# A change to a kernel

A Trainium2 kernel in Tile for eight cores. Each change is traced through the code before it is run; then its result is given, and at the end why.

## The inputs

From the reference program:

~~~python
kernel_name = 'mk_seq_postln_d2_jaxref_r8_61ea13'
~~~

The reference program's inputs, by name, type and shape, before any split over the cores:

~~~text
L0_attn_x: bfloat16 [1, 2048, 128]
L0_attn_Wq: bfloat16 [128, 128]
L0_attn_bq: bfloat16 [128]
L0_attn_Wk: bfloat16 [128, 32]
L0_attn_bk: bfloat16 [32]
L0_attn_Wv: bfloat16 [128, 32]
L0_attn_bv: bfloat16 [32]
L0_attn_Wo: bfloat16 [128, 128]
L0_attn_bo: bfloat16 [128]
L0_ffn_w1: bfloat16 [128, 512]
L0_ffn_b1: bfloat16 [512]
L0_ffn_w2: bfloat16 [512, 128]
L0_ffn_b2: bfloat16 [128]
L1_attn_Wq: bfloat16 [128, 128]
L1_attn_Wk: bfloat16 [128, 128]
L1_attn_Wv: bfloat16 [128, 128]
L1_attn_Wo: bfloat16 [128, 128]
L1_attn_bo: bfloat16 [128]
L1_ffn_w1_w: bfloat16 [512, 128]
L1_ffn_w1_s: bfloat16 [512]
L1_ffn_w2_w: bfloat16 [512, 128]
L1_ffn_w2_s: bfloat16 [512]
L1_ffn_h1_w: bfloat16 [512, 512]
L1_ffn_h1_s: bfloat16 [512]
L1_ffn_h2_w: bfloat16 [512, 512]
L1_ffn_h2_s: bfloat16 [512]
L1_ffn_w3_w: bfloat16 [128, 512]
L1_ffn_w3_s: bfloat16 [128]
~~~

## The kernel

This version passes the check below. Parts that the changes do not touch are left out, as marked.

~~~python
import contextlib
import numpy as np
import concourse.bass as bass
from concourse import mybir
BF = mybir.dt.bfloat16
F32 = mybir.dt.float32
ACT = mybir.ActivationFunctionType
ALU = mybir.AluOpType
GROUP = [list(range(8))]
EPS = 1e-5
L_LO = 1e-20
L_HI = 1e20
def input_shard_spec():
    return {}
def _bf16(a):
    import ml_dtypes
    return np.asarray(a, np.float32).astype(ml_dtypes.bfloat16)
def _tables():
    freq = np.exp(-(np.arange(0, 8, 2, dtype=np.float32) / 8) * np.log(np.float32(10000.0))).astype(np.float32)
    fd = np.repeat(freq, 2)
    sg = np.tile(np.array([-1.0, 1.0], np.float32), 4)
    p = np.arange(128)
# ... lines 23 to 51 left out
def kernel(tc, ins, outs):
    nc = tc.nc
    out = outs[0]
    X = ins["L0_attn_x"]
# ... lines 56 to 59 left out
    d_fb = nc.inline_tensor(fb_np, name="c_fb")
    PEng = mybir.EngineType.PE
    AEng = mybir.EngineType.Activation
    DEng = mybir.EngineType.DVE
    PoolEng = mybir.EngineType.Pool
    with tc.sbuf_pool(name="sb", bufs=1) as sb, tc.manual_schedule(engines={PEng, AEng, DEng, PoolEng}), \
            contextlib.ExitStack() as stack:
        pools = {}
        def open_psum(name):
            pools["cm"] = tc.psum_pool(name=name, bufs=1, reuse_waits="tile")
            pools["ps"] = pools["cm"].__enter__()
        def close_psum():
            pools["cm"].__exit__(None, None, None)
        n_tile = [0]
        def T(shape, dt, name=None, tag=None, bufs=None):
            n_tile[0] += 1
            kw = {}
            if tag:
                kw["tag"] = tag
            if bufs:
                kw["bufs"] = bufs
            return pools.get("sb", sb).tile(shape, dt, name=name or f"t{n_tile[0]}", **kw)
        def PS(shape, dt=F32, tag="S"):
            n_tile[0] += 1
            return pools["ps"].tile(shape, dt, name=f"ps{n_tile[0]}", tag=tag, bufs={"S": 2, "F": 6, "T": 2, "B": 2}.get(tag, 1))
        open_psum("ps0")
        xh = [T([128, 8, 128], BF, f"xh{h}") for h in range(2)]
        ident = T([128, 256], BF, "ident")
# ... lines 88 to 92 left out
        core = T([128, 52], F32, "core")
        wo0 = T([128, 128], BF, "wo0")
        bob = T([128, 3, 128], BF, "bob")
        w1 = T([128, 512], BF, "w1")
        w2 = T([128, 4, 128], BF, "w2")
        wq1 = T([128, 128], BF, "wq1")
        wk1 = T([128, 128], BF, "wk1")
        wv1 = T([128, 128], BF, "wv1")
        wo1 = T([128, 128], BF, "wo1")
        tw = {}
# ... lines 103 to 105 left out
        negh = T([128, 1], F32, "negh")
# ... lines 107 to 114 left out
        def xap(h):
            return X[0, 1024 * h:1024 * h + 1024, :].rearrange("(p i) f -> p i f", i=8)
        def row(ap):
            return ap[:].unsqueeze(0)
# ... lines 119 to 128 left out
        def load_h1(j):
            nc.sync.dma_start(out=raw_h1[:, 2 * j:2 * j + 2, :],
                              in_=ins["L1_ffn_h1_w"][256 * j:256 * j + 256, :].rearrange("(c p) i -> p c i", p=128))
# ... lines 132 to 147 left out
        for n, (co, ci) in {"w1": (4, 128), "w2": (4, 128), "h1": (4, 512), "h2": (4, 512), "w3": (1, 512)}.items():
# ... lines 149 to 153 left out
        I = ident[:, 0:128]
        J = ident[:, 128:256]
# ... lines 156 to 158 left out
        def mm(o, l, r, start, stop):
            nc.tensor.matmul(o, l, r, start=start, stop=stop, skip_group_check=True)
        def exact_max():
            with tc.sbuf_pool(name="fb", bufs=1) as fsb:
# ... lines 163 to 167 left out
                THR = fb[:, 256:512].rearrange("p (a b) -> p a b", a=16)
                headm, eye16 = fb[:, 512:528], fb[:, 528:544]
                RN = fb[:, 544:800].rearrange("p (n c) -> p n c", n=16)
# ... lines 171 to 174 left out
                KT = T([128, 16, 128], BF, "fKT")
                QT = T([128, 16, 128], BF, "fQT")
                VN = T([128, 16, 16, 9], BF, "fVN")
# ... lines 178 to 180 left out
                QX = T([128, 16, 128], BF, "fQX")
                MN = T([128, 16, 128], BF, "fMN")
                MT = T([128, 16, 128], BF, "fMT")
# ... lines 184 to 187 left out
                R = T([16, 16, 128], BF, "fR")
                P = T([128, 16, 128], BF, "fP")
# ... lines 190 to 196 left out
                hS = T([128, 4, 128], F32, "fhS")
                def tr(dst, src):
                    n = src.shape[1]
                    pt = PS([128, 1024], BF, tag="B")
                    nc.tensor.transpose(pt[0:n, 0:128], src, I)
                    nc.vector.tensor_copy(dst, pt[0:n, 0:128])
                def rope(dst, src, rn, nh):
                    s3 = src.rearrange("p (h d) -> p h d", d=8)
                    c3 = rn[:, 0:8].unsqueeze(1).to_broadcast([128, nh, 8])
                    n3 = rn[:, 8:16].unsqueeze(1).to_broadcast([128, nh, 8])
                    a3 = tmp["t1"][:, 0:8 * nh].rearrange("p (h d) -> p h d", d=8)
                    b3 = tmp["t2"][:, 0:8 * nh].rearrange("p (h d) -> p h d", d=8)
                    nc.vector.tensor_tensor(a3, s3, c3, op=ALU.mult)
                    nc.vector.tensor_tensor(b3[:, :, 0::2], s3[:, :, 1::2], n3[:, :, 0::2], op=ALU.mult)
                    nc.vector.tensor_tensor(b3[:, :, 1::2], s3[:, :, 0::2], n3[:, :, 1::2], op=ALU.mult)
                    nc.vector.tensor_tensor(dst, a3, b3, op=ALU.add)
                def ln(z, outs_):
                    layernorm(z, "f", outs_)
                def project(layer, n):
                    xr = X32[:, bass.ds(n, 1), :].rearrange("p o f -> p (o f)")
                    nc.vector.tensor_copy(tmp["xb"][:], xr)
# ... lines 218 to 246 left out
                def block(layer, n):
# ... lines 248 to 255 left out
                    for h in range(16):
                        S = PS([128, 4, 512], tag="A")
# ... lines 258 to 266 left out
                    O = PS([128, 16, 9], tag="O")
                    mm(O[:].rearrange("p h d -> p (h d)"), zer[:, 0:128], zer[:, 0:144], True, False)
                    for kb in range(16):
                        S = PS([128, 4, 512], tag="A")
# ... lines 271 to 279 left out
                    nc.vector.tensor_tensor(tmp["at"][:].rearrange("p (h d) -> p h d", d=8), O[:, :, 0:8],
                                            rec[:].unsqueeze(2).to_broadcast([128, 16, 8]), op=ALU.mult)
# ... lines 282 to 290 left out
                    if layer == 0:
                        ph = PS([128, 512], tag="B")
                        for c in range(4):
                            mm(ph[:, 128 * c:128 * c + 128], brow[:, 192 + 128 * c:320 + 128 * c], ones[:], True, False)
                            mm(ph[:, 128 * c:128 * c + 128], w1[:, 128 * c:128 * c + 128], x1T[:], False, True)
                        nc.scalar.activation(hA[:].rearrange("p c q -> p (c q)"), ph[:], ACT.Gelu)
                        last, w_out = hA, w2
                        nc.vector.tensor_tensor(x1[:], x1[:], bob[:, 1, :], op=ALU.add)
                    else:
                        def dense(n_, src):
                            ph_ = PS([128, 4, 128], tag="B")
                            for c in range(4):
                                for k, s_ in enumerate(src):
                                    mm(ph_[:, c, :], WT[n_][:, k, 128 * c:128 * c + 128], s_, k == 0, k == len(src) - 1)
                            return ph_
                        def act(dst, ph_, n_, func):
                            for c in range(4):
                                nc.scalar.activation(dst[:, c, :], ph_[:, c, :], func, scale=scf[n_][:, c:c + 1])
                        act(hS, dense("w1", [x1T[:]]), "w1", ACT.Silu)
                        nc.vector.tensor_tensor(hA[:], dense("w2", [x1T[:]])[:], hS[:], op=ALU.mult)
                        act(hB, dense("h1", [hA[:, k, :] for k in range(4)]), "h1", ACT.Gelu)
                        act(hA, dense("h2", [hB[:, k, :] for k in range(4)]), "h2", ACT.Gelu)
                        last, w_out = hA, WT["w3"]
                    py = PS([128, 512], tag="B")
                    for c in range(4):
                        mm(py[:, 0:128], last[:, c, :], w_out[:, c, :], c == 0, c == 3)
                    nc.vector.tensor_tensor(z[:], py[:, 0:128], x1[:], op=ALU.add)
                    if layer == 0:
                        ln(z[:], [xr])
                    else:
                        ln(z[:], [tmp["yb"][:]])
                        nc.sync.dma_start(out=out[0, bass.ds(n * 128, 128), :], in_=tmp["yb"][:])
# ... lines 323 to 334 left out
        nc.gpsimd.memset(Pseg[4][:], 0.0)
        nc.gpsimd.tensor_copy(mask[:], core[:, 36:52])
        def pool_late():
            for c in (3, 5, 2, 1):
                nc.gpsimd.memset(Pseg[c][:], 0.0)
            for t in range(2):
                nc.gpsimd.tensor_tensor(xown[t][:], xh[t][:, bass.ds(pid_p, 1), :].rearrange("p o q -> p (o q)"),
                                        bob[:, 0, :], op=ALU.add)
            nc.gpsimd.memset(V1[:, :, :, 8], 1.0)
            for n, (raw, sc, co, ci) in tw.items():
                nc.gpsimd.dma_start(out=sc[:], in_=ins[f"L1_ffn_{n}_s"][:].rearrange("(c p) -> p c", p=128),
                                    allow_slow_non_contiguous=True)
        xown = [T([128, 128], F32, f"xown{t}") for t in range(2)]
        xTo = [T([128, 128], BF, f"xTo{t}") for t in range(2)]
        Qx = {}
        avail = set()
        def blockcols(src, kbr):
            return src[:, kbr].rearrange("p r c -> p (r c)")
        def perm(ap):
            return ap.rearrange("p (s u d) -> p u s d", s=4, u=4)
        class L0:
            def __init__(self, h, pro):
                self.h, self.pro = h, pro
            def two(self, tags, dt):
                if self.pro:
                    return [PS([128, 1024], dt, tag=t)[:, 0:512] for t in tags]
                pt = PS([128, 1024], dt, tag="M")
                return [pt[:, 0:512], pt[:, 512:1024]]
            def evac(self, j, dst, src):
                if self.pro and j == 0:
                    nc.scalar.activation(dst, src, ACT.Copy)
                else:
                    nc.vector.tensor_copy(dst, src)
            def xt(self):
                h = self.h
                pt = self.two(("X0", "X1"), BF)
                for i in range(8):
                    o = 128 * (i % 4)
                    nc.tensor.transpose(pt[i // 4][:, o:o + 128], xh[h][:, i, :], J)
                for j in range(2):
                    self.evac(j, xT[h][:, :, 4 * j:4 * j + 4, :], pt[j].rearrange("p (i k c) -> p k i c", i=4, k=8))
            def own(self):
                h = self.h
                nc.vector.tensor_copy(xTo[h][:].rearrange("p (k c) -> p k c", c=16),
                                      xT[h][:, :, bass.ds(pid_v, 1), :].rearrange("p k o c -> p k (o c)"))
            def kvbias(self):
                pk = PS([128, 512], tag="KV" if self.pro else "M")
                self.pkv = pk[:].rearrange("p (k n) -> p k n", k=8)
                mm(self.pkv, ones[:], brow[:, 0:64].unsqueeze(1).to_broadcast([128, 8, 64]), True, False)
            def kv(self):
                for k in range(7, -1, -1):
                    mm(self.pkv[:, k, :], blockcols(xT[self.h], 7 - k), wkv[:], False, k == 0)
# ... lines 387 to 402 left out
            def vcopy(self):
                h = self.h
                self.evac(0, V0[:, 8 * h:8 * h + 8, :, 0:8], self.pkv[:, :, 32:64].rearrange("p k (g d) -> p k g d", g=4))
            def kt(self):
                pt = self.two(("KA", "KB"), BF)
                for k in range(8):
                    o = 128 * (k % 4)
                    nc.tensor.transpose(pt[k // 4][:, o:o + 128], self.krr[:, k].rearrange("p c d -> p (c d)"), I)
                v = KT0[self.h][:].rearrange("p i q -> p (i q)")
                for j in range(2):
                    self.evac(j, v[:, 512 * j:512 * j + 512], pt[j])
            def q(self):
                h = self.h
                self.pq = PS([128, 512], tag="Q" if self.pro else "M")[:, 0:128]
                mm(self.pq, ones[:], perm(brow[:, 64:192]), True, False)
                mm(self.pq, xTo[h][:], perm(wq0[:]), False, True)
# ... lines 419 to 436 left out
            def qt(self):
                pt = PS([128, 1024], BF, tag="QT" if self.pro else "M")
                nc.tensor.transpose(pt[:, 0:128], self.qr[:], I)
                make_qx((0, self.h), pt[:, 0:128])
        def make_qx(key, pq, act=False):
            q = T([128, 4, 128], BF, f"Qx{key}")
            n = 2 if act else 4
            nc.vector.tensor_tensor(q[:, 0:n], pq.unsqueeze(1).to_broadcast([128, n, 128]),
                                    maskcol[:, 0:n].unsqueeze(2).to_broadcast([128, n, 128]), op=ALU.mult)
            for s in range(n, 4):
                nc.scalar.activation(q[:, s], pq, ACT.Copy, scale=maskcol[:, s:s + 1])
            Qx[key] = q
            avail.add(("Q",) + key)
        Obank = {}
        def banks_for(t):
            d = 8 * t
            units = [[(kb, 128)] for kb in range(d // 2)]
            units += [[(d + 4, 64)], [(d + 3, 80), (d + 5, 48)], [(d + 2, 96), (d + 6, 32)],
                      [(d + 1, 112), (d + 7, 16)], [(d, 128)]]
            units += [[(kb, 128)] for kb in range(d // 2, d)]
            return [(u, g) for u in units for g in range(4)]
        def chunked(banks):
            n = len(banks)
            cuts = list(range(0, n, 3))
            if n % 3 == 1:
                cuts = list(range(0, n - 4, 3)) + [n - 4, n - 2]
            cuts.append(n)
            return [banks[i:j] for i, j in zip(cuts, cuts[1:])]
        class Chunk:
            def __init__(self, layer, t, banks, first, KT, kmap, V):
                self.layer, self.t, self.banks, self.first = layer, t, banks, first
                self.KT, self.kmap, self.V = KT, kmap, V
                runs = []
                for b, (u, g) in enumerate(banks):
                    if runs and (runs[-1][0] == u or (runs[-1][0][0][1] == 128 and u[0][1] == 128)):
                        runs[-1][2] = b + 1
                    else:
                        runs.append([u, b, b + 1])
                self.runs = runs
                cols = sum(4 * w for u, g in banks for kb, w in u)
                n_exp = sum(len(r_[0]) if r_[0][0][1] != 128 else 1 for r_ in runs)
                self.t_exp = cols / 1200 + 0.051 * n_exp
                self.t_s = 0.59 if n_exp == 1 else 0.72
                self.t_pv = [0.027 * 4 * len(u) for u, g in banks]
            def scores(self):
                self.S = PS([128, 3, 512])
                q = Qx[(self.layer, self.t)]
                for j in range(2):
                    for b, (u, g) in enumerate(self.banks):
                        if j < len(u):
                            kb, w = u[j]
                            off = 0 if j == 0 else 4 * u[0][1]
                            mm(self.S[:, b, off:off + 4 * w], self.kmap(self.KT, kb)[32 * g:32 * g + 32, :],
                               q[32 * g:32 * g + 32, :, 0:w], True, True)
# ... lines 491 to 511 left out
            def masks(self):
                d = 8 * self.t
                for u, b0, b1 in self.runs:
                    if u[0][1] == 128:
                        bs = [b for b in range(b0, b1) if self.banks[b][0][0][0] == d]
                        if bs:
                            v = self.P[:, bs[0]:bs[-1] + 1, :].rearrange("p b (s q) -> p b s q", s=4)[:, :, :, 112:128]
                            n = len(bs)
                            nc.vector.tensor_tensor(v, v, mask[:].unsqueeze(1).unsqueeze(1).to_broadcast([128, n, 4, 16]),
                                                    op=ALU.mult)
                    else:
                        g0, g1 = self.banks[b0][1], self.banks[b1 - 1][1] + 1
                        for kb, w in u:
                            v = Pseg[kb % 8][:, g0:g1, :, w - 16:w]
                            nc.vector.tensor_tensor(
                                v, v, mask[:].unsqueeze(1).unsqueeze(1).to_broadcast([128, g1 - g0, 4, 16]), op=ALU.mult)
            def pv(self, mid=lambda b: None):
                if self.first and self.t == 0:
                    Obank[self.layer] = PS([128, 2, 16, 9], tag="O")
                    mm(Obank[self.layer][:].rearrange("p a b c -> p (a b c)"), zer[:, 0:128], zer[:], True, False)
                O = Obank[self.layer]
                for b, (u, g) in enumerate(self.banks):
                    for j, (kb, w) in enumerate(u):
                        for s in range(4):
                            h = 4 * s + g if self.layer == 0 else 4 * g + s
                            hv = s if self.layer == 0 else h
                            mm(O[:, self.t, h, :], self.src[(b, j)][:, s, :], self.V[:, kb, hv, :], False, False)
                    mid(b)
        def chunks_of(layer, t, KT, kmap, V):
            return [Chunk(layer, t, bk, i == 0, KT, kmap, V) for i, bk in enumerate(chunked(banks_for(t)))]
        def layernorm(z, tag, outs_):
            st = T([128, 6], F32, tag="st" + tag, bufs=2)
            mv = T([128, 2], F32, tag="mv" + tag, bufs=2)
            ve = T([128, 1], F32, tag="ve" + tag, bufs=2)
            rs = T([128, 1], F32, tag="rs" + tag, bufs=2)
            nc.vector.bn_stats(st[:], z)
            nc.vector.bn_aggr(mv[:], st[:])
            nc.vector.tensor_scalar(ve[:], mv[:, 1:2], EPS, None, op0=ALU.add)
            nc.gpsimd.tensor_tensor(rs[:], ve[:], negh[:], op=ALU.pow)
            for o in outs_:
                nc.vector.tensor_scalar(o, z, mv[:, 0:1], rs[:], op0=ALU.subtract, op1=ALU.mult)
# ... lines 553 to 556 left out
        okall = T([128, 8, 16], BF, "okall")
        cc1 = {}
        every = [T([128, 8, 128], BF, f"every{t}") for t in range(2)]
        def attn_out(layer, t, wo, resid):
            O = Obank[layer]
            rec = T([128, 16], F32, tag="rec", bufs=2)
            at = T([128, 16, 8], BF, tag="at", bufs=2)
            nc.vector.reciprocal(rec[:], O[:, t, :, 8])
            nc.vector.tensor_tensor(at[:], O[:, t, :, 0:8], rec[:].unsqueeze(2).to_broadcast([128, 16, 8]), op=ALU.mult)
            yield 0, 0.85, 0
            pt = PS([128, 1024], BF, tag="M")
            nc.tensor.transpose(pt[:, 0:128], at[:].rearrange("p h d -> p (h d)"), J)
            aT = T([128, 128], BF, tag="aT", bufs=2)
            nc.vector.tensor_copy(aT[:], pt[:, 0:128])
            yield 0.11, 0.6, 0.6
            py = PS([128, 512], tag="M")
            mm(py[:, 0:128], aT[:], wo[:], True, True)
            z = T([128, 128], F32, tag="z", bufs=2)
            nc.vector.tensor_tensor(z[:], py[:, 0:128], resid, op=ALU.add)
            zt[(layer, t)] = z
            recs[(layer, t)] = rec
        def flags(layer, t):
            rec = recs[(layer, t)]
            ol = T([128, 16], F32, tag="ol", bufs=2)
            nc.gpsimd.tensor_scalar(ol[:], rec[:], 1.0 / L_HI, 1.0 / L_LO, op0=ALU.max, op1=ALU.min)
            nc.gpsimd.tensor_tensor(okf[:, 2 * layer + t, :], ol[:], rec[:], op=ALU.subtract)
        x2 = [T([128, 128], F32, f"x2{t}") for t in range(2)]
        x2T = [T([128, 128], BF, f"x2T{t}") for t in range(2)]
        def transposed(src, perm, dst):
            pt = PS([128, 1024], BF, tag="M")
            nc.tensor.transpose(pt[:, 0:128], src, perm)
            nc.vector.tensor_copy(dst, pt[:, 0:128])
# ... lines 589 to 629 left out
        def l1_kv(h):
# ... lines 631 to 633 left out
            for half in (1, 0):
# ... lines 635 to 637 left out
                nc.vector.tensor_copy(KT1[h][:, 4 * half:4 * half + 4, :], pk[:].rearrange("p (k q) -> p k q", k=4))
                yield 0.43, 0, 0.95
            avail.add(("K", 1, h))
            for half in range(2):
                pv = PS([128, 512], tag="M")
                for k in range(4):
                    mm(pv[:, 128 * k:128 * k + 128], blockcols(xb, 7 - (4 * half + k)), wv1[:], True, True)
                k0 = 8 * h + 4 * half
                nc.vector.tensor_copy(V1[:, k0:k0 + 4, :, 0:8], pv[:].rearrange("p (k h d) -> p k h d", k=4, h=16))
                yield 0.43, 0, 0.95
            avail.add(("V", 1, h))
        WT = {}
        scf = {}
        def weights(names):
            for n in names:
                raw, sc, co, ci = tw[n]
                sw = raw
                if n in ("w2", "w3"):
                    scw = T([128, co], F32, f"scf_{n}")
                    nc.gpsimd.tensor_copy(scw[:], sc[:])
                    sw = T([128, co, ci], BF, f"sw_{n}")
                    for c in range(co):
                        nc.vector.tensor_scalar(sw[:, c, :], raw[:, c, :], scw[:, c:c + 1], None, op0=ALU.mult)
                    yield 0, 1.0, 0
                nk = ci // 128
                wt = WT[n] if n == "h1" else T([128, nk, co * 128], BF, f"wt_{n}")
                WT[n] = wt
                blocks = [(k, c) for k in range(nk) for c in range(co) if n != "h1" or c >= 2]
                for i in range(0, len(blocks), 2):
                    pt = PS([128, 1024], BF, tag="M")
                    for j, (k, c) in enumerate(blocks[i:i + 2]):
                        nc.tensor.transpose(pt[:, j * 128:j * 128 + 128], sw[:, c, 128 * k:128 * k + 128], I)
                    k, c = blocks[i]
                    dst = wt[:].rearrange("p k o -> p (k o)")[:, (k * co + c) * 128:(k * co + c) * 128 + 256]
                    nc.vector.tensor_copy(dst, pt[:, 0:256])
                    yield 0.22, 0, 0.55
        def kmap0(KT, kb):
            return KT[kb // 8][:, kb % 8, :]
        def kmap1(KT, kb):
            return KT[kb // 8][:, 7 - kb % 8, :]
        x3 = [T([128, 128], F32, f"x3{t}") for t in range(2)]
        x3T = T([128, 256], BF, "x3T")
        def l1_post(t):
            yield from attn_out(1, t, wo1, x2[t][:])
            z = zt[(1, t)]
            x3b = T([128, 128], BF, tag="x1b", bufs=2)
            layernorm(z[:], "", [x3b[:], x3[t][:]])
            flags(1, t)
            if t == 1:
                warm(16)
            yield 0.11, 2.4, 0.6
            transposed(x3b[:], I, x3T[:, 128 * t:128 * t + 128])
        def run(gen):
            for _ in gen:
                pass
        tasks = []
        clk = {"pe": 0.0, "act": 0.0, "m": 0.0}
        def add(gen, prio, delay=0.0):
            tasks.append({"g": gen, "p": prio, "ready": clk["pe"] + delay, "held": False})
            tasks.sort(key=lambda t_: t_["p"])
        def step(t_):
            clk["pe"] = max(clk["pe"], t_["ready"])
            try:
                r_ = next(t_["g"])
# ... lines 702 to 721 left out
        def advance(slot, room=1e9, force=False):
            for _ in range(3):
                best = None
                for t_ in tasks:
                    if t_["held"]:
                        if slot == "a":
                            best = t_
                            break
                        continue
                    if not force and (t_["ready"] > clk["pe"] + 0.05 or clk["m"] > clk["pe"] + 0.05):
                        continue
                    if clk["m"] > 1e8:
                        continue
                    if t_["p"] >= 2 and not force and room < clk.get("floor", -0.6):
                        continue
                    best = t_
                    break
                if best is None:
                    return
                if force and clk["m"] < 1e8:
                    clk["pe"] = max(clk["pe"], clk["m"])
                p0 = clk["pe"]
                step(best)
                room -= clk["pe"] - p0
                if force:
                    return
        def half1():
            B = L0(1, False)
# ... lines 750 to 767 left out
        if True:
            A = L0(0, True)
# ... lines 770 to 774 left out
            def h1_half(j, tag):
                pt = PS([128, 1024], BF, tag=tag)
                for k in range(4):
                    for c in range(2):
                        o = (2 * k + c) * 128
                        nc.tensor.transpose(pt[:, o:o + 128], raw_h1[:, 2 * j + c, 128 * k:128 * k + 128], I)
                dst = WT["h1"][:, :, 256 * j:256 * j + 256]
                src = pt[:].rearrange("p (k o) -> p k o", k=4)
                nc.vector.tensor_copy(dst, src)
            WT["h1"] = T([128, 4, 512], BF, "wt_h1")
            A.qrope()
            A.krope()
            A.vcopy()
            A.qt()
            A.kt()
            h1_half(0, "W0")
            pool_late()
            for n in ("w1", "h1", "h2"):
                scf[n] = T([128, 4], F32, f"scf_{n}")
                nc.gpsimd.tensor_copy(scf[n][:], tw[n][1][:])
            close_psum()
            open_psum("ps1")
            avail |= {("K", 0, 0), ("V", 0, 0)}
            runs = [(0, 0, KT0, kmap0, V0), (0, 1, KT0, kmap0, V0), (1, 0, KT1, kmap1, V1), (1, 1, KT1, kmap1, V1)]
            clist = []
            for k, r_ in enumerate(runs):
                for c_ in chunks_of(*r_):
                    c_.run = k
                    clist.append(c_)
            def need(keys):
                k = 0
                while not keys <= avail:
                    advance("a", force=True)
                    k += 1
                    assert k < 200, (keys, avail)
            def emit_scores(i):
                c_ = clist[i]
                keys = {("Q", c_.layer, c_.t)}
                for u, g in c_.banks:
                    for kb, w in u:
                        keys.add(("K", c_.layer, kb // 8))
                need(keys)
                c_.scores()
                st = max(clk["pe"], clist[i - 2].end + 0.2 if i > 1 else 0) + 0.11
                clk["pe"] = st + c_.t_s
                c_.s_ready = clk["pe"] + 0.3
# ... lines 821 to 824 left out
            for i, c_ in enumerate(clist):
# ... lines 826 to 837 left out
                if prev:
                    need({("V", prev.layer, kb // 8) for u, g in prev.banks for kb, w in u})
                    clk["pe"] += 0.11
                    def mid(b_):
                        clk["pe"] += prev.t_pv[b_]
                        left[0] -= prev.t_pv[b_]
                        advance("m", lim - clk["pe"] - left[0])
                    prev.pv(mid)
                    if prev.run < c_.run:
                        if c_.run == 1:
                            def after0():
                                yield from l0_post(0)
                                yield from l1_kv(0)
                            add(after0(), 1)
                            add(weights(["w1", "w2", "h1", "h2", "w3"]), 2)
                        elif c_.run == 2:
                            def after1():
                                yield from l0_post(1)
                                yield from l1_kv(1)
                            add(after1(), 1)
                        else:
                            add(l1_post(0), 1.5)
                        advance("b")
            clist[-1].pv()
            clk["pe"] += 1
            while tasks:
                advance("a", force=True)
            last_post = l1_post(1)
            wtile = PS([128, 3, 512])
            def warm(n):
                for _ in range(n):
                    mm(wtile[:, 0, 0:128], wo1[:], wo0[:], True, True)
            for n_warm in (6, 3, 3, 3):
                warm(n_warm)
                if next(last_post, None) is None:
                    break
        close_psum()
        open_psum("ps2")
        def bank():
            return PS([128, 2, 256], tag="F")
        def linear4(wt, src):
            pr = [bank(), bank()]
            for kk in range(2):
                for c in range(4):
                    for k in (2 * kk, 2 * kk + 1):
                        mm(pr[c // 2][:, c % 2, :], wt[:, k, 128 * c:128 * c + 128], src[k],
                           k == 0 and c % 2 == 0, k == 3)
            return pr
        def act4(pr, n, func, dt=BF):
            res = []
            for c in range(4):
                o = T([128, 256], dt, f"{n}_act{c}")
                nc.scalar.activation(o[:], pr[c // 2][:, c % 2, :], func, scale=scf[n][:, c:c + 1])
                res.append(o)
            return res
        u1, u2 = [bank(), bank()], [bank(), bank()]
        for i in range(2):
            for u_, n in ((u1, "w1"), (u2, "w2")):
                for c in (2 * i, 2 * i + 1):
                    mm(u_[i][:, c % 2, :], WT[n][:, 0, 128 * c:128 * c + 128], x3T[:], True, True)
        ha = [T([128, 256], BF, f"ha{i}") for i in range(4)]
        sil = act4(u1, "w1", ACT.Silu, F32)
        for c in range(4):
            nc.vector.tensor_tensor(ha[c][:], u2[c // 2][:, c % 2, :], sil[c][:], op=ALU.mult)
        hb = act4(linear4(WT["h1"], [h_[:] for h_ in ha]), "h1", ACT.Gelu)
        hc = act4(linear4(WT["h2"], [h_[:] for h_ in hb]), "h2", ACT.Gelu)
        cc = cc1["cc"]
        ok4 = T([128, 4, 16], BF, "ok4")
        nc.vector.tensor_scalar(ok4[:], okf[:], 0.0, None, op0=ALU.is_equal)
        nc.vector.tensor_reduce(okb[:], ok4[:].rearrange("p a h -> p h a"), axis=mybir.AxisListType.X, op=ALU.min)
        ok_inc = cc.remote_dma_broadcast_einops(okall[:], okb[:], remote_sem=cc.sems[2], repeat="R p f -> S p R f")
        cc.wait_inc(cc.sems[2], ok_inc, acquire=[okall[:]])
        z3 = [T([128, 128], F32, f"z3{t}") for t in range(2)]
        mv3 = T([128, 2, 2], F32, "mv3")
        ve3 = T([128, 2], F32, "ve3")
        rs3 = T([128, 2], F32, "rs3")
        py = [PS([128, 512], tag="T") for t in range(2)]
        for t in range(2):
            for k in range(4):
                mm(py[t][:, 0:128], hc[k][:, 128 * t:128 * t + 128], WT["w3"][:, k, :], k == 0, k == 3)
        yb = [T([128, 128], BF, f"yb{t}") for t in range(2)]
        incs = []
        def stats(t):
            st = T([128, 6], F32, f"st3{t}")
            nc.vector.bn_stats(st[:], z3[t][:])
            nc.vector.bn_aggr(mv3[:, t, :], st[:])
            nc.vector.tensor_scalar(ve3[:, t:t + 1], mv3[:, t, 1:2], EPS, None, op0=ALU.add)
            nc.gpsimd.tensor_tensor(rs3[:, t:t + 1], ve3[:, t:t + 1], negh[:], op=ALU.pow)
        for t in range(2):
            nc.vector.tensor_tensor(z3[t][:], py[t][:, 0:128], x3[t][:], op=ALU.add)
            stats(t)
        for t in range(2):
            nc.vector.tensor_scalar(yb[t][:], z3[t][:], mv3[:, t, 0:1], rs3[:, t:t + 1], op0=ALU.subtract, op1=ALU.mult)
            incs.append(cc.remote_dma_broadcast_einops(every[t][:], yb[t][:], remote_sem=cc.sems[t], repeat="R p f -> S p R f"))
        for t in range(2):
            cc.wait_inc(cc.sems[t], incs[t], acquire=[every[t][:]])
            eng = (nc.sync, nc.scalar)[t]
            eng.dma_start(out=out[0, 1024 * t:1024 * t + 1024, :].rearrange("(j r) f -> j r f", r=8), in_=every[t][:])
        cc1["cm"].__exit__(None, None, None)
        oki = T([1, 1], mybir.dt.int32, "oki")
        okc = T([128, 1], BF, "okc")
        one = T([128, 1], BF, "one")
        nc.vector.memset(one[:], 1.0)
        with nc.allow_low_precision("counts up to 128 are exact in bf16"):
            nc.vector.tensor_reduce(okc[:], okall[:].rearrange("p r f -> p (r f)"), axis=mybir.AxisListType.X, op=ALU.add)
        okp = PS([128, 512], tag="T")
        mm(okp[0:1, 0:1], okc[:], one[:], True, True)
        nc.vector.tensor_copy(oki[:], okp[0:1, 0:1])
        n_ok = nc.values_load(oki[0:1, 0:1], min_val=0, max_val=16384,
                              skip_runtime_bounds_check_because="a count of 16384 zeros and ones")
        close_psum()
        with tc.If(n_ok < 16384):
            exact_max()
~~~

## The check

Each version is built for the chip and then run in the instruction-level simulator with its race detector on. The run must end, and the outputs must be finite and agree with the reference within bounds. A version can fail by a data race, a semaphore race, a deadlock, NaN or inf, wrong values, a read of memory that it has not written, or a refusal by the build. The simulator fills memory that was never written with NaN and refuses most reads of bytes that still belong to an earlier tile. Tile gives a tile its slot at its first write; tiles of one tag take their slots in the order in which the code first writes them, while other ready work may be reordered; a deadlock over slots is found when the kernel is built.

## Change 1, to the kernel above

~~~diff
--- before.py
+++ after.py
@@ -68,6 +68,9 @@
         def open_psum(name):
             pools["cm"] = tc.psum_pool(name=name, bufs=1, reuse_waits="tile")
             pools["ps"] = pools["cm"].__enter__()
+        def open_o():
+            pools["cmO"] = tc.psum_pool(name="psO", bufs=1, reuse_waits="tile")
+            pools["O"] = pools["cmO"].__enter__()
         def close_psum():
             pools["cm"].__exit__(None, None, None)
         n_tile = [0]
@@ -81,7 +84,7 @@
             return pools.get("sb", sb).tile(shape, dt, name=name or f"t{n_tile[0]}", **kw)
         def PS(shape, dt=F32, tag="S"):
             n_tile[0] += 1
-            return pools["ps"].tile(shape, dt, name=f"ps{n_tile[0]}", tag=tag, bufs={"S": 2, "F": 6, "T": 2, "B": 2}.get(tag, 1))
+            return pools["ps"].tile(shape, dt, name=f"ps{n_tile[0]}", tag=tag, bufs={"S": 2, "B": 2}.get(tag, 1))
         open_psum("ps0")
         xh = [T([128, 8, 128], BF, f"xh{h}") for h in range(2)]
         ident = T([128, 256], BF, "ident")
@@ -305,7 +308,8 @@
                             return ph_
                         def act(dst, ph_, n_, func):
                             for c in range(4):
-                                nc.scalar.activation(dst[:, c, :], ph_[:, c, :], func, scale=scf[n_][:, c:c + 1])
+                                nc.scalar.activation(dst[:, c, :], ph_[:, c, :], func,
+                                                     scale={"w1": 2.0, "h1": scf["h1"][:, c:c + 1], "h2": 1.0}[n_])
                         act(hS, dense("w1", [x1T[:]]), "w1", ACT.Silu)
                         nc.vector.tensor_tensor(hA[:], dense("w2", [x1T[:]])[:], hS[:], op=ALU.mult)
                         act(hB, dense("h1", [hA[:, k, :] for k in range(4)]), "h1", ACT.Gelu)
@@ -344,9 +348,18 @@
             for n, (raw, sc, co, ci) in tw.items():
                 nc.gpsimd.dma_start(out=sc[:], in_=ins[f"L1_ffn_{n}_s"][:].rearrange("(c p) -> p c", p=128),
                                     allow_slow_non_contiguous=True)
+            for n in ("h1", "w1", "w2", "w3", "h2"):
+                raw, sc, co, ci = tw[n]
+                scf[n] = T([128, co], F32, f"scf_{n}")
+                nc.gpsimd.tensor_scalar(scf[n][:], sc[:], 0.5 if n == "w1" else 1.0, None, op0=ALU.mult)
+                if n != "h1":
+                    for c in range(co):
+                        nc.gpsimd.tensor_scalar(raw[:, c, :], raw[:, c, :], scf[n][:, c:c + 1], None, op0=ALU.mult)
         xown = [T([128, 128], F32, f"xown{t}") for t in range(2)]
         xTo = [T([128, 128], BF, f"xTo{t}") for t in range(2)]
         Qx = {}
+        WT = {}
+        scf = {}
         avail = set()
         def blockcols(src, kbr):
             return src[:, kbr].rearrange("p r c -> p (r c)")
@@ -527,7 +540,7 @@
                                 v, v, mask[:].unsqueeze(1).unsqueeze(1).to_broadcast([128, g1 - g0, 4, 16]), op=ALU.mult)
             def pv(self, mid=lambda b: None):
                 if self.first and self.t == 0:
-                    Obank[self.layer] = PS([128, 2, 16, 9], tag="O")
+                    Obank[self.layer] = pools["O"].tile([128, 2, 16, 9], F32, name=f"O{self.layer}", tag="O", bufs=1)
                     mm(Obank[self.layer][:].rearrange("p a b c -> p (a b c)"), zer[:, 0:128], zer[:], True, False)
                 O = Obank[self.layer]
                 for b, (u, g) in enumerate(self.banks):
@@ -646,19 +659,9 @@
                 nc.vector.tensor_copy(V1[:, k0:k0 + 4, :, 0:8], pv[:].rearrange("p (k h d) -> p k h d", k=4, h=16))
                 yield 0.43, 0, 0.95
             avail.add(("V", 1, h))
-        WT = {}
-        scf = {}
         def weights(names):
             for n in names:
                 raw, sc, co, ci = tw[n]
-                sw = raw
-                if n in ("w2", "w3"):
-                    scw = T([128, co], F32, f"scf_{n}")
-                    nc.gpsimd.tensor_copy(scw[:], sc[:])
-                    sw = T([128, co, ci], BF, f"sw_{n}")
-                    for c in range(co):
-                        nc.vector.tensor_scalar(sw[:, c, :], raw[:, c, :], scw[:, c:c + 1], None, op0=ALU.mult)
-                    yield 0, 1.0, 0
                 nk = ci // 128
                 wt = WT[n] if n == "h1" else T([128, nk, co * 128], BF, f"wt_{n}")
                 WT[n] = wt
@@ -666,7 +669,7 @@
                 for i in range(0, len(blocks), 2):
                     pt = PS([128, 1024], BF, tag="M")
                     for j, (k, c) in enumerate(blocks[i:i + 2]):
-                        nc.tensor.transpose(pt[:, j * 128:j * 128 + 128], sw[:, c, 128 * k:128 * k + 128], I)
+                        nc.tensor.transpose(pt[:, j * 128:j * 128 + 128], raw[:, c, 128 * k:128 * k + 128], I)
                     k, c = blocks[i]
                     dst = wt[:].rearrange("p k o -> p (k o)")[:, (k * co + c) * 128:(k * co + c) * 128 + 256]
                     nc.vector.tensor_copy(dst, pt[:, 0:256])
@@ -676,17 +679,15 @@
         def kmap1(KT, kb):
             return KT[kb // 8][:, 7 - kb % 8, :]
         x3 = [T([128, 128], F32, f"x3{t}") for t in range(2)]
-        x3T = T([128, 256], BF, "x3T")
+        x3T = [T([128, 128], BF, f"x3T{t}") for t in range(2)]
         def l1_post(t):
             yield from attn_out(1, t, wo1, x2[t][:])
             z = zt[(1, t)]
             x3b = T([128, 128], BF, tag="x1b", bufs=2)
             layernorm(z[:], "", [x3b[:], x3[t][:]])
             flags(1, t)
-            if t == 1:
-                warm(16)
             yield 0.11, 2.4, 0.6
-            transposed(x3b[:], I, x3T[:, 128 * t:128 * t + 128])
+            transposed(x3b[:], I, x3T[t][:])
         def run(gen):
             for _ in gen:
                 pass
@@ -789,10 +790,8 @@
             A.kt()
             h1_half(0, "W0")
             pool_late()
-            for n in ("w1", "h1", "h2"):
-                scf[n] = T([128, 4], F32, f"scf_{n}")
-                nc.gpsimd.tensor_copy(scf[n][:], tw[n][1][:])
             close_psum()
+            open_o()
             open_psum("ps1")
             avail |= {("K", 0, 0), ("V", 0, 0)}
             runs = [(0, 0, KT0, kmap0, V0), (0, 1, KT0, kmap0, V0), (1, 0, KT1, kmap1, V1), (1, 1, KT1, kmap1, V1)]
@@ -858,93 +857,136 @@
                         else:
                             add(l1_post(0), 1.5)
                         advance("b")
-            clist[-1].pv()
-            clk["pe"] += 1
             while tasks:
                 advance("a", force=True)
-            last_post = l1_post(1)
-            wtile = PS([128, 3, 512])
+            close_psum()
+            open_psum("ps2")
+            def bank(tag):
+                return PS([128, 4, 128], tag=tag)
+            class F1:
+                def __init__(self, t):
+                    self.t = t
+                    self.ha = {}
+                def u(self):
+                    self.u1, self.u2 = bank("A0"), bank("A1")
+                    for u_, n in ((self.u1, "w1"), (self.u2, "w2")):
+                        for c in range(4):
+                            mm(u_[:, c, :], WT[n][:, 0, 128 * c:128 * c + 128], x3T[self.t][:], c == 0, True)
+                def tanh(self, n):
+                    self.th = T([128, 4, 128], F32, f"th{self.t}")
+                    for i in range(0, 4, n):
+                        nc.scalar.activation(self.th[:, i:i + n, :], self.u1[:, i:i + n, :], ACT.Tanh)
+                def gate(self, i):
+                    r = slice(2 * i, 2 * i + 2)
+                    sl = T([128, 2, 128], F32, f"sl{self.t}{i}")
+                    nc.vector.scalar_tensor_tensor(sl[:], self.th[:, r, :], 1.0, self.u1[:, r, :], op0=ALU.add, op1=ALU.mult)
+                    self.ha[i] = T([128, 2, 128], BF, f"ha{self.t}{i}")
+                    nc.vector.tensor_tensor(self.ha[i][:], self.u2[:, r, :], sl[:], op=ALU.mult)
+                def lin(self, n, kk, src):
+                    if kk == 0:
+                        tags = ("A2", "A3") if n == "h1" else ("A4", "A5")
+                        self.b = [PS([128, 2, 256], tag=g)[:, :, 0:128] for g in tags]
+                        order = [(k, c) for k in range(2) for c in range(4)]
+                    else:
+                        order = [(k, c) for c in range(4) for k in (2, 3)]
+                    for k, c in order:
+                        mm(self.b[c // 2][:, c % 2, :], WT[n][:, k, 128 * c:128 * c + 128], src[k],
+                           k == 0 and c % 2 == 0, k == 3)
+                def a1(self):
+                    return [self.ha[k // 2][:, k % 2, :] for k in range(4)]
+                def h1(self, kk):
+                    self.lin("h1", kk, self.a1())
+                def g1(self):
+                    self.hb = [T([128, 128], BF, f"hb{self.t}{c}") for c in range(4)]
+                    for c in range(4):
+                        nc.scalar.activation(self.hb[c][:], self.b[c // 2][:, c % 2, :], ACT.Gelu,
+                                             scale=scf["h1"][:, c:c + 1])
+                def h2(self, kk):
+                    self.lin("h2", kk, [h_[:] for h_ in self.hb])
+                def g2(self):
+                    self.hc = [T([128, 2, 128], BF, f"hc{self.t}{c}") for c in range(2)]
+                    for i in range(2):
+                        nc.scalar.activation(self.hc[i][:], self.b[i][:], ACT.Gelu)
+                def w3(self):
+                    self.py = bank("A0" if self.t == 0 else "A1")
+                    for k in range(4):
+                        mm(self.py[:, 0, :], self.hc[k // 2][:, k % 2, :], WT["w3"][:, k, :], k == 0, k == 3)
+            f0, f1 = F1(0), F1(1)
+            post = l1_post(1)
+            wtile = bank("A5")
             def warm(n):
                 for _ in range(n):
-                    mm(wtile[:, 0, 0:128], wo1[:], wo0[:], True, True)
-            for n_warm in (6, 3, 3, 3):
-                warm(n_warm)
-                if next(last_post, None) is None:
-                    break
-        close_psum()
-        open_psum("ps2")
-        def bank():
-            return PS([128, 2, 256], tag="F")
-        def linear4(wt, src):
-            pr = [bank(), bank()]
-            for kk in range(2):
-                for c in range(4):
-                    for k in (2 * kk, 2 * kk + 1):
-                        mm(pr[c // 2][:, c % 2, :], wt[:, k, 128 * c:128 * c + 128], src[k],
-                           k == 0 and c % 2 == 0, k == 3)
-            return pr
-        def act4(pr, n, func, dt=BF):
-            res = []
-            for c in range(4):
-                o = T([128, 256], dt, f"{n}_act{c}")
-                nc.scalar.activation(o[:], pr[c // 2][:, c % 2, :], func, scale=scf[n][:, c:c + 1])
-                res.append(o)
-            return res
-        u1, u2 = [bank(), bank()], [bank(), bank()]
-        for i in range(2):
-            for u_, n in ((u1, "w1"), (u2, "w2")):
-                for c in (2 * i, 2 * i + 1):
-                    mm(u_[i][:, c % 2, :], WT[n][:, 0, 128 * c:128 * c + 128], x3T[:], True, True)
-        ha = [T([128, 256], BF, f"ha{i}") for i in range(4)]
-        sil = act4(u1, "w1", ACT.Silu, F32)
-        for c in range(4):
-            nc.vector.tensor_tensor(ha[c][:], u2[c // 2][:, c % 2, :], sil[c][:], op=ALU.mult)
-        hb = act4(linear4(WT["h1"], [h_[:] for h_ in ha]), "h1", ACT.Gelu)
-        hc = act4(linear4(WT["h2"], [h_[:] for h_ in hb]), "h2", ACT.Gelu)
+                    mm(wtile[:, 0, :], wo1[:], wo0[:], True, True)
+            f0.u()
+            f0.tanh(4)
+            clist[-1].pv()
+            warm(6)
+            next(post)
+            f0.gate(0)
+            next(post)
+            f0.gate(1)
+            warm(3)
+            next(post)
+            f0.h1(0)
+            f0.h1(1)
+            f0.g1()
+            warm(4)
+            next(post, None)
+            f0.h2(0)
+            f1.u()
+            f1.tanh(2)
+            f1.gate(0)
+            f1.gate(1)
+            f0.h2(1)
+            f0.g2()
+            f1.h1(0)
+            f1.h1(1)
+            f1.g1()
         cc = cc1["cc"]
         ok4 = T([128, 4, 16], BF, "ok4")
         nc.vector.tensor_scalar(ok4[:], okf[:], 0.0, None, op0=ALU.is_equal)
         nc.vector.tensor_reduce(okb[:], ok4[:].rearrange("p a h -> p h a"), axis=mybir.AxisListType.X, op=ALU.min)
         ok_inc = cc.remote_dma_broadcast_einops(okall[:], okb[:], remote_sem=cc.sems[2], repeat="R p f -> S p R f")
         cc.wait_inc(cc.sems[2], ok_inc, acquire=[okall[:]])
-        z3 = [T([128, 128], F32, f"z3{t}") for t in range(2)]
-        mv3 = T([128, 2, 2], F32, "mv3")
-        ve3 = T([128, 2], F32, "ve3")
-        rs3 = T([128, 2], F32, "rs3")
-        py = [PS([128, 512], tag="T") for t in range(2)]
-        for t in range(2):
-            for k in range(4):
-                mm(py[t][:, 0:128], hc[k][:, 128 * t:128 * t + 128], WT["w3"][:, k, :], k == 0, k == 3)
+        oki = T([1, 1], mybir.dt.int32, "oki")
+        okc = T([128, 1], BF, "okc")
+        one = T([128, 1], BF, "one")
+        nc.vector.memset(one[:], 1.0)
         yb = [T([128, 128], BF, f"yb{t}") for t in range(2)]
         incs = []
-        def stats(t):
+        def finish(t, py):
+            z3 = T([128, 128], F32, f"z3{t}")
             st = T([128, 6], F32, f"st3{t}")
-            nc.vector.bn_stats(st[:], z3[t][:])
-            nc.vector.bn_aggr(mv3[:, t, :], st[:])
-            nc.vector.tensor_scalar(ve3[:, t:t + 1], mv3[:, t, 1:2], EPS, None, op0=ALU.add)
-            nc.gpsimd.tensor_tensor(rs3[:, t:t + 1], ve3[:, t:t + 1], negh[:], op=ALU.pow)
-        for t in range(2):
-            nc.vector.tensor_tensor(z3[t][:], py[t][:, 0:128], x3[t][:], op=ALU.add)
-            stats(t)
-        for t in range(2):
-            nc.vector.tensor_scalar(yb[t][:], z3[t][:], mv3[:, t, 0:1], rs3[:, t:t + 1], op0=ALU.subtract, op1=ALU.mult)
+            mv = T([128, 2], F32, f"mv3{t}")
+            ve = T([128, 1], F32, f"ve3{t}")
+            rs = T([128, 1], F32, f"rs3{t}")
+            nc.vector.tensor_tensor(z3[:], py, x3[t][:], op=ALU.add)
+            nc.vector.bn_stats(st[:], z3[:])
+            nc.vector.bn_aggr(mv[:], st[:])
+            nc.vector.tensor_scalar(ve[:], mv[:, 1:2], EPS, None, op0=ALU.add)
+            nc.gpsimd.tensor_tensor(rs[:], ve[:], negh[:], op=ALU.pow)
+            nc.vector.tensor_scalar(yb[t][:], z3[:], mv[:, 0:1], rs[:], op0=ALU.subtract, op1=ALU.mult)
             incs.append(cc.remote_dma_broadcast_einops(every[t][:], yb[t][:], remote_sem=cc.sems[t], repeat="R p f -> S p R f"))
+        f0.w3()
+        finish(0, f0.py[:, 0, :])
+        f1.h2(0)
+        f1.h2(1)
+        f1.g2()
+        f1.w3()
+        with nc.allow_low_precision("counts up to 128 are exact in bf16"):
+            nc.vector.tensor_reduce(okc[:], okall[:].rearrange("p r f -> p (r f)"), axis=mybir.AxisListType.X, op=ALU.add)
+        okp = PS([128, 512], tag="M")
+        mm(okp[0:1, 0:1], okc[:], one[:], True, True)
+        nc.vector.tensor_copy(oki[:], okp[0:1, 0:1])
+        finish(1, f1.py[:, 0, :])
         for t in range(2):
             cc.wait_inc(cc.sems[t], incs[t], acquire=[every[t][:]])
             eng = (nc.sync, nc.scalar)[t]
             eng.dma_start(out=out[0, 1024 * t:1024 * t + 1024, :].rearrange("(j r) f -> j r f", r=8), in_=every[t][:])
         cc1["cm"].__exit__(None, None, None)
-        oki = T([1, 1], mybir.dt.int32, "oki")
-        okc = T([128, 1], BF, "okc")
-        one = T([128, 1], BF, "one")
-        nc.vector.memset(one[:], 1.0)
-        with nc.allow_low_precision("counts up to 128 are exact in bf16"):
-            nc.vector.tensor_reduce(okc[:], okall[:].rearrange("p r f -> p (r f)"), axis=mybir.AxisListType.X, op=ALU.add)
-        okp = PS([128, 512], tag="T")
-        mm(okp[0:1, 0:1], okc[:], one[:], True, True)
-        nc.vector.tensor_copy(oki[:], okp[0:1, 0:1])
         n_ok = nc.values_load(oki[0:1, 0:1], min_val=0, max_val=16384,
                               skip_runtime_bounds_check_because="a count of 16384 zeros and ones")
         close_psum()
+        pools["cmO"].__exit__(None, None, None)
         with tc.If(n_ok < 16384):
             exact_max()
~~~

### Trace

1. The diff, hunk by hunk.
 - `open_o` adds a second PSUM pool, `psO`.
 - `PS` loses the buffer counts for "F" and "T".
 - The fallback's `act` takes constant scales for "w1" and "h2".
 - `pool_late` makes all `scf` tiles and scales the raw w1, w2, w3 and h2 in place on GpSimd.
 - `WT` and `scf` are created earlier.
 - `O` tiles come from `psO`.
 - `weights` transposes `raw` directly.
 - `x3T` becomes two tiles, and `warm(16)` goes from `l1_post`.
 - `open_o()` runs between `ps0` and `ps1`.
 - The tail becomes class `F1` with tags A0 to A5 and M in `ps2`. The last `pv` moves after the task drain and into `ps2`. `finish` replaces `stats`, and `okp` moves to tag M.

2. Does PSUM fit? In `ps1`, S is [128,3,512] fp32, 3 banks with 2 buffers, so 6. M takes 1 and O in `psO` 1, so 8 of 8. In `ps2`, `bank` is 4·128·4 = 2048 bytes, one bank. The [128,2,256] tile is one bank too. A0 to A5 make 6, M one, O one: 8. The exits are nested: `ps1` closes, `ps2` opens and closes, then `cmO`. The fallback's printed tags A (4 banks), O (1) and B (2) come after `pools["cmO"].__exit__`, so 7 fit.

3. Can the O slot deadlock? O1's first write waits for O0's readers in `l0_post(1)`. That is the same one-buffer tag with the same positions in the chunk loop, since only the pool changed. Layer 1's O must now outlive `ps1`, and it does, because `psO` stays open until after `n_ok`.

4. Does moving `clist[-1].pv()` past `close_psum()` lose something? It reads `self.src` (the exponentials in SBUF), `V` and O. The old code called it straight after the loop, so exp and masks for the last chunk are emitted within the loop. Its S tile has all its accessors before the close. The matmuls use `False, False` on O, whose bits were set by the start matmul with `zer`. By the Trainium skill's PSUM page a start clears only its own bank, and none of A0 to A5 or M is O's bank. The accumulation survives.

5. Are the weights and `x3T[0]` ready at `f0.u()`? `while tasks: advance("a", force=True)` empties `weights` and `l1_post(0)`. The latter was added when `c_.run` reached 3, and it ends with `transposed(..., x3T[t][:])`. Every operand of `f0.u` therefore has an earlier writer.

6. Generator count for `post`: `attn_out` yields twice and `l1_post` once. The three plain `next(post)` calls land on those yields, and `next(post, None)` runs the transpose into `x3T[1]`. `f1.u()` follows it. No StopIteration escapes.

7. Tag order, first trip to last.
 - A0 holds f0.u1, f1.u1, f0.py. f0.u1's last reader is `f0.gate(1)`, before `f1.u`; f1.u1's last is `f1.gate(1)`, before `f0.w3`.
 - A1 holds f0.u2, f1.u2, f1.py, and closes likewise.
 - A2 and A3 hold f0's h1, read by `f0.g1`, then f1's h1.
 - A4 and A5 hold f0's h2, read by `f0.g2`, then f1's h2.
 - A5 first holds `wtile`. Its warm calls (6, 3, 4) all precede `f0.h2(0)`, so no accessor follows its successor's first write.
 - M holds pt, py and pt of `post`, then `okp`.
 In each tag the old tile's last accessor is written before the new tile's first write, so the ordered queues meet no slot cycle.

8. Written bits in `u`: start is `c == 0`. It clears the whole bank, and c = 1, 2, 3 find clear bits and overwrite. In `lin`, pass 0 runs (0,0) start, (0,1) overwrite, (0,2) start in the other bank, (0,3) overwrite, then k = 1 adds. Pass 1 adds k = 2 and 3 for each c. `f0.h2(0)` and `f0.h2(1)` are separated by `f1.u`, which writes A0 and A1 only. `self.b` is replaced only after `g1` has been issued. The sums are complete.

9. Bank conflicts: `f1.tanh(2)` reads A0 in two ScalarE halves, and `f1.gate(0)` reads A0 on VectorE, needing only the first half. Could the second half meet the gate? ScalarE and VectorE reads of one bank do collide on the chip. Both halves are traced before the gate, on one tile; Tile orders a same-bank pair of two engines within a tensor. `g1` and `g2` read after their matmuls, under the same rule.

10. Operands: `scalar_tensor_tensor(sl, th, 1.0, u1)` has one PSUM input, and `tensor_tensor(ha, u2, sl)` has one. GpSimd's new instructions touch `sc`, `raw` and `scf` in SBUF only. `rs` and `ve` are in SBUF too. PSUM outputs are fp32 matmuls or bf16 transposes.

11. Arithmetic: w1 rows carry s/2, so u1 = sx/2 and (tanh(u1)+1)·u1 is silu(sx). w2, w3 and h2 carry s per output row, since `raw[:, c, :]` has row 128c+p on partition p and `sc` is loaded as `(c p) -> p c`. `g2` rightly has no scale, and `g1` uses `scf["h1"]` with h1 unscaled. In the fallback, `2.0` restores sx for Silu and `1.0` suits h2. The extra bf16 rounding on w1 and h2 is of the size w2 and w3 already had.

12. Is `raw` loaded before `pool_late` scales it? The loads stand in left-out lines (132 to 153 in part), so the exact call is unseen. The scale DMAs precede the scaling within `pool_late`, and Tile orders a later in-place write after an earlier traced load. `raw_h1`, which `h1_half` transposes earlier, is not altered. `weights` runs after `pool_late`, so its transposes read scaled data. `scf` and `WT` exist before the call, though after the definition of `pool_late`; a closure resolves at call time.

13. Shapes: `hc[i]` is [128,2,128], matching `self.b[i]`, a 0:128 view of two 256 columns. `w3` reads `hc[k//2][:, k%2, :]` against `WT["w3"][:, k, :]`, matching channels 0 to 511. `finish` takes a [128,128] view and `x3[t]`.

14. Semaphores: `sems[2]` still has one broadcast and one wait, ahead of both yb broadcasts. `sems[0]` and `sems[1]` keep one broadcast and one wait each, and `incs` is filled 0 then 1. The VectorE reduce over `okall` now precedes `finish(1)`, so it depends on peers' flags. Every core sends those before reaching the reduce, so no core cycle forms. `cc1["cm"]` exits after both waits.

15. SBUF: th adds 4 KiB and sl 4 KiB; the four old fp32 silu tiles (4 KiB) and two `sw` tiles (2 KiB) go. Growth is about 2 KiB, and the total cannot be formed.

16. Weighing: no fault was followed to an end. The riskiest new access is the last `pv` into O after `ps1` is closed, closed by `pools["O"].tile(...)` in a pool that outlives it. Next is the in-place scaling of `raw`, whose loads are unseen. The forecast is that the version passes.

Verdict before the run: it passes the check (chance of passing: 80 in 100).

### Result

The version passed the check.

## Why change 1 passed

A near version was refused by the build:

~~~text
AssertionError: tensor_tensor: in0 and in1 cannot both be in PSUM; an instruction reads at most one non-scalar input from PSUM (copy one to SBUF first)
~~~

From that version to this one:

~~~diff
--- before.py
+++ after.py
@@ -867,4 +867,5 @@
                 def __init__(self, t):
                     self.t = t
+                    self.ha = {}
                 def u(self):
                     self.u1, self.u2 = bank("A0"), bank("A1")
@@ -876,13 +877,10 @@
                     for i in range(0, 4, n):
                         nc.scalar.activation(self.th[:, i:i + n, :], self.u1[:, i:i + n, :], ACT.Tanh)
-                def prod(self, n):
-                    self.pr = T([128, 4, 128], F32, f"pr{self.t}")
-                    for i in range(0, 4, n):
-                        nc.vector.tensor_tensor(self.pr[:, i:i + n, :], self.u2[:, i:i + n, :], self.u1[:, i:i + n, :],
-                                                op=ALU.mult)
-                    self.ha = [T([128, 2, 128], BF, f"ha{self.t}{i}") for i in range(2)]
                 def gate(self, i):
-                    nc.vector.scalar_tensor_tensor(self.ha[i][:], self.th[:, 2 * i:2 * i + 2, :], 1.0,
-                                                   self.pr[:, 2 * i:2 * i + 2, :], op0=ALU.add, op1=ALU.mult)
+                    r = slice(2 * i, 2 * i + 2)
+                    sl = T([128, 2, 128], F32, f"sl{self.t}{i}")
+                    nc.vector.scalar_tensor_tensor(sl[:], self.th[:, r, :], 1.0, self.u1[:, r, :], op0=ALU.add, op1=ALU.mult)
+                    self.ha[i] = T([128, 2, 128], BF, f"ha{self.t}{i}")
+                    nc.vector.tensor_tensor(self.ha[i][:], self.u2[:, r, :], sl[:], op=ALU.mult)
                 def lin(self, n, kk, src):
                     if kk == 0:
@@ -922,5 +920,4 @@
             f0.u()
             f0.tanh(4)
-            f0.prod(4)
             clist[-1].pv()
             warm(6)
@@ -939,5 +936,4 @@
             f1.u()
             f1.tanh(2)
-            f1.prod(2)
             f1.gate(0)
             f1.gate(1)
~~~

The change most easily breaks in the new gating, because u1 and u2 both come from `bank("A0")` and `bank("A1")`, which are PSUM tiles. SiLU times u2 needs both.

In `gate`, `scalar_tensor_tensor(sl[:], self.th[:, r, :], 1.0, self.u1[:, r, :], ...)` takes th from SBUF and only u1 from PSUM. It writes sl to SBUF. `tensor_tensor(self.ha[i][:], self.u2[:, r, :], sl[:], ...)` then takes only u2 from PSUM.

The near version's `prod` multiplied `self.u2[:, i:i + n, :]` by `self.u1[:, i:i + n, :]` in one `tensor_tensor`, and the build stopped. The message gives the rule but not the pair; in that diff only this instruction fits, likely at `f0.prod(4)`, its first call.

The rule of one PSUM tensor input stands in the message. The Trainium skill's PSUM page agrees, and adds that on trn2 the second input is read as zeros without an error. Unrefused, the near version would likely lose the FFN product on a chip (not run).

The other structural risk is the last `pv` after `ps1` closes. It is held by `pools["O"].tile(...)`, whose pool closes only after `ps2`. Starts into A0 to A5 or M clear other banks, so O's sums stay.

The trace in hindsight. The forecast was right. Step 10 decided it: it counted one PSUM input in `scalar_tensor_tensor` and one in `tensor_tensor`, the very point on which the near version was refused. Step 16 ranked the late `pv` as riskiest instead; steps 3 and 4 close it by pool lifetime and banks.

The recounts hold: 7 banks in each of `ps1` and `ps2`, 8 with the one of `psO`, three yields against three plain `next(post)` calls, and about 2 KiB of SBUF growth.

Steps 3, 4 and 12 rest partly on left-out lines: `l0_post`, the exp and mask calls in the loop, and the raw loads. The pass settles these for the simulator. It does not show that the `exact_max` arm's new scales were exercised.

To carry over. When a VectorE gating step is rewritten to take matmul results straight from PSUM, count the PSUM tensor inputs of every instruction: at most one, with the other operand or intermediate in SBUF.
